# A change to a kernel

A Trainium2 kernel in raw Bass. Each change is traced through the code before it is run; then its result is given, and at the end why.

## The inputs

The reference program's inputs, by name, type and shape:

~~~text
x: float32 [4, 512, 256]
ctx_1024: float32 [4, 512, 256]
L0_xattn_Wq: float32 [256, 32]
L0_xattn_bq: float32 [32]
L0_xattn_Wk: float32 [256, 32]
L0_xattn_bk: float32 [32]
L0_xattn_Wv: float32 [256, 32]
L0_xattn_bv: float32 [32]
L0_xattn_Wo: float32 [32, 256]
L0_xattn_bo: float32 [256]
L0_ffn_ln_gamma: float32 [256]
L0_ffn_ln_beta: float32 [256]
L0_ffn_Wr: float32 [8, 256]
L0_ffn_W12: float32 [8, 2048, 256]
L0_ffn_W3: float32 [8, 256, 1024]
L1_xattn_Wq: float32 [256, 256]
L1_xattn_bq: float32 [256]
L1_xattn_Wkv: float32 [256, 512]
L1_xattn_bkv: float32 [512]
L1_xattn_Wout: float32 [256, 256]
L1_xattn_bout: float32 [256]
L1_ffn_gate_w: float32 [15, 256]
L1_ffn_fc1_w: float32 [15, 512, 256]
L1_ffn_fc1_b: float32 [15, 512]
L1_ffn_geglu_mult: float32 [15, 256]
L1_ffn_fc2_w: float32 [15, 256, 256]
L1_ffn_fc2_b: float32 [15, 256]
L1_ffn_s_fc1_w: float32 [1024, 256]
L1_ffn_s_fc1_b: float32 [1024]
L1_ffn_s_geglu_mult: float32 [512]
L1_ffn_s_fc2_w: float32 [256, 512]
L1_ffn_s_fc2_b: float32 [256]
~~~

## The kernel

This version passes the check below. Parts that the changes do not touch are left out, as marked.

~~~python
from contextlib import ExitStack
import concourse.bass as bass
from concourse import mybir
F32 = mybir.dt.float32
F32R = mybir.dt.float32r
BF16 = mybir.dt.bfloat16
I32 = mybir.dt.int32
U32 = mybir.dt.uint32
ALU = mybir.AluOpType
ACT = mybir.ActivationFunctionType
AX = mybir.AxisListType
P = 128
BATCH, SEQ, D = 4, 512, 256
TOK = BATCH * SEQ
NT = TOK // P
TPB = SEQ // P
KD = D // P
EPS = 1e-5
HP = 16
GH = 4
VW = 32
Q_TERMS = (0, 0, 0, 1, 1, 2)
# ... lines 23 to 28 stand in the diff
TILES1 = (TOK * K1 + E1 * (P - 1)) // P
FAR = 1 << 20
# ... lines 31 to 33 left out
class Link:
    def __init__(self, eng, sem):
        self.eng, self.sem, self.count = eng, sem, 0
# ... lines 37 to 41 left out
    def sb(name, shape, dt=F32):
        return ctx.enter_context(nc.sbuf_tensor(name, shape, dt))
    def ps(name, shape):
        return ctx.enter_context(nc.psum_tensor(name, shape, F32))
    def sem(name):
        return ctx.enter_context(nc.semaphore(name))
    return sb, ps, sem
class Norm:
    def __init__(self, sb, sem, name):
        self.stats, self.mv, self.dev = sb(f"st{name}", [P, NT, 6]), sb(f"mv{name}", [P, NT, 2]), sb(f"dev{name}", [P, NT])
        self.var_ready, self.dev_done, self.done = sem(f"var_ready{name}"), sem(f"dev_done{name}"), sem(f"done{name}")
def norm_stats(dve, link, ln, src, b):
    for t in range(b * TPB, (b + 1) * TPB):
        ins = dve.bn_stats(ln.stats[:, t, :], src[:, t, :])
    link(ins)
    for t in range(b * TPB, (b + 1) * TPB):
        ins = dve.bn_aggr(ln.mv[:, t, :], ln.stats[:, t, :])
    ins.then_inc(ln.var_ready, 1)
def norm_root(act, env, ln, b):
    act.wait_ge(ln.var_ready, b + 1)
    ts = slice(b * TPB, (b + 1) * TPB)
    act.activation(ln.dev[:, ts], ln.mv[:, ts, 1], ACT.Sqrt, bias=env.eps[:, :]).then_inc(ln.dev_done, 1)
def norm_apply(dve, link, ln, src, dst, b):
    dve.wait_ge(ln.dev_done, b + 1)
    ts = slice(b * TPB, (b + 1) * TPB)
    link(dve.reciprocal(ln.dev[:, ts], ln.dev[:, ts]))
# ... lines 68 to 81 stand in the diff
            for m in (env.ident, env.sums):
                pool.memset(m[:, :], 0.0)
# ... lines 84 to 86 left out
            pool.memset(env.earlier[:, :, :], 1.0).then_inc(const0, 1)
# ... lines 88 to 90 left out
            pool.affine_select(out=env.sums[:, :], in_=env.sums[:, :], compare_op=ALU.not_equal, fill=1.0,
                               base=-HP, pattern=[[-VW, GH]], channel_multiplier=1)
            pool.affine_select(out=env.before[:, :], in_=env.before[:, :], compare_op=ALU.is_gt, fill=0.0,
                               base=0, pattern=[[1, P]], channel_multiplier=-1)
            pool.affine_select(out=env.earlier[:, :, :], in_=env.earlier[:, :, :], compare_op=ALU.is_gt,
# ... lines 96 to 107 stand in the diff
    L, hd, halves, gpb = lay.name, lay.hd, lay.halves, lay.gpb
    heads, width = lay.heads, lay.heads * HP
    with ExitStack() as ctx:
        sb, ps, sem = scope(nc, ctx)
        ctxT = sb(f"ctxT{L}", [P, KD, TOK])
        XN = sb(f"XN{L}", [P, NT, D])
        XNT = sb(f"XNT{L}", [P, KD, TOK])
# ... lines 115 to 130 stand in the diff
            sem(f"{n}{L}") for n in ("qk_ready", "p1_done", "r1_done", "p2_done", "p3_done"))
        st = env.stacks
        block = ctx.enter_context(nc.Block())
        units = [(w, half, b) for w in "kq" for b in range(BATCH) for half in range(halves)]
        n_k = halves * BATCH
# ... lines 136 to 172 stand in the diff
                for w in "qkv":
                    pool.memset(W[w][:, :, :], 0.0)
                for w in "qk":
                    pool.memset(bias[w][:, :], 0.0)
            pool.memset(bv[:, :], 0.0).then_inc(w_zero, 1)
# ... lines 178 to 187 stand in the diff
        @block.vector
        def _(dve):
            link = Link(dve, chain)
            dve.memset(env.VA[:, 0:lay.groups, :, :], 1.0).then_inc(va_ones, 1)
            def remain(i):
# ... lines 193 to 209 stand in the diff
                    i = b * halves + half
                    remain(i)
                    if i:
                        third(i - 1)
                if b == BATCH - 1:
                    third(n_k - 1)
                if experts:
                    dve.wait_ge(added, (b + 1) * TPB * experts.K)
# ... lines 218 to 227 left out
        def _(act):
            act.wait_ge(va_ones, 1)
            for t in range(NT):
                act.wait_ge(v_ready, t + 1)
                b, kt = divmod(t, TPB)
                dst = env.VA[:, b * gpb:(b + 1) * gpb, kt, :].rearrange("p g (h c) -> p g h c", c=VW)
                src = pv[:, t % 2, 0:width].rearrange("p (g h c) -> p g h c", h=GH, c=HP)
                for g in range(gpb):
                    ins_ = act.copy(dst[:, g, :, 0:HP], src[:, g, :, :])
                ins_.then_inc(v_done, 1)
# ... lines 238 to 250 stand in the diff
                    act.copy(XNT[:, k, b * SEQ:(b + 1) * SEQ], tp[:, k, :]).then_inc(xnt_done, 1)
            for b in range(BATCH):
                for half in range(halves):
                    i = b * halves + half
# ... lines 255 to 261 left out
            for b in range(BATCH):
                if b + 1 < BATCH:
                    turned(b + 1)
                for half in range(halves):
                    i = n_k + b * halves + half
                    first(i)
                    if i > n_k:
                        second(i - 1)
# ... lines 270 to 278 stand in the diff
                    pe.matmul(pv[:, t % 2, 0:width], ctxT[:, k, t * P:(t + 1) * P], W["v"][:, k, :],
                              start=(k == 0), stop=False)
                pe.matmul(pv[:, t % 2, 0:width], env.ones[0:1, :], bv[:, :],
                          start=False, stop=True).then_inc(v_ready, 1)
            def unit(i):
                w, half, b = units[i]
                src = ctxT if w == "k" else XNT
                if i >= 2:
                    pe.wait_ge(r1_done, i - 1)
# ... lines 288 to 291 left out
            def turn(b):
                pe.wait_ge(ln.done, (b + 1) * TPB)
                for k in range(KD):
                    if b:
                        pe.wait_ge(xnt_done, (b - 1) * KD + k + 1)
                    for j in range(TPB):
# ... lines 298 to 306 stand in the diff
                pe.wait_ge(xnt_done, KD * (b + 1))
                for half in range(halves):
                    unit(n_k + b * halves + half)
class Stacks:
    def __init__(self, sb, sem, lay):
# ... lines 312 to 318 stand in the diff
    n, slot, st = r * SLOTS + c, c % SLOTS, env.stacks
    for stack, terms, w in ((st.QS, Q_TERMS, "q"), (st.KS, K_TERMS, "k")):
        for i, part in enumerate(terms):
            sp.dma_start(stack[HP * i:HP * (i + 1), slot, :, :],
                         env.scr[w][part, n, :, :].rearrange("(h d) t -> d h t", d=HP)).then_inc(st.qk_loaded[slot], 16)
def attend(nc, env, ins, lay):
    L, NG = lay.name, lay.groups
    with ExitStack() as ctx:
        sb, ps, sem = scope(nc, ctx)
        st = env.stacks
# ... lines 329 to 345 left out
        block = ctx.enter_context(nc.Block())
# ... lines 347 to 358 left out
        def _(sp):
            def shift(r, c):
                n, slot = r * SLOTS + c, c % SLOTS
                sp.wait_ge(nm_done, n + 1)
# ... lines 363 to 370 stand in the diff
            def step(r, c):
                if not last(r, c, 3):
                    wait(sp, s2_ready, 8 * (r * SLOTS + c))
                    load_stacks(sp, env, r, c + 3)
                if not last(r, c, 1):
                    shift(r, c + 1)
            steps(sp, step)
            load_out_weights(sp, env, ins, lay)
        @block.gpsimd
# ... lines 380 to 385 stand in the diff
        @block.tensor
        def _(pe):
            def maxima(r, c, h, q):
                n, slot = r * SLOTS + c, c % SLOTS
                if h == 0 and q == 0:
                    pe.wait_ge(qk_loaded[slot], loads * (r + c // SLOTS + 1))
# ... lines 392 to 400 left out
            def scores(r, c, h, u):
                n, slot = r * SLOTS + c, c % SLOTS
                if h == 0 and u == 0:
                    pe.wait_ge(nm_loaded[slot], 16 * SHIFT * (r + c // SLOTS + 1))
# ... lines 405 to 471 left out
        def _(act):
# ... lines 473 to 510 left out
        def _(dve):
# ... lines 512 to 561 left out
def softmax_top(dve, link, env, w, E, K, floor):
# ... lines 563 to 569 left out
        ins = dve.max(w.top[:, t, :], w.pr[:, t, :])
    link(ins)
    for t in range(NT):
        ins = dve.max_index(w.idx[:, t, :], w.top[:, t, :], w.pr[:, t, :])
    link(ins)
    link(dve.tensor_copy(w.idf[:, :, :], w.idx[:, :, 0:K].rearrange("p t k -> p k t")))
    for k in range(K):
        ins = dve.tensor_tensor(w.hot[:, k, :, :], env.iota[:, 0:E].unsqueeze(1).to_broadcast(wide),
# ... lines 578 to 583 left out
    src, dst, d = w.all, w.tmp, 1
    while d < NT:
        if 2 * d >= NT:
            dst = w.run[:, 1:NT + 1, :]
        dve.tensor_copy(dst[:, 0:d, :], src[:, 0:d, :])
        link(dve.tensor_tensor(dst[:, d:NT, :], src[:, d:NT, :], src[:, 0:NT - d, :], ALU.add))
        src, dst, d = dst, w.pr if dst is w.tmp else w.tmp, 2 * d
# ... lines 591 to 594 left out
    w.lg, w.ex, w.pr, w.all, w.tmp = (sb(f"{n}{L}", [P, NT, E]) for n in ("lg", "ex", "pr", "all", "tmp"))
# ... lines 596 to 600 left out
    w.slot = sb(f"pos{L}", [P, K, NT])
    return w
def out_projection(pe, env, lay, po, wo_ready, x_done):
    pe.wait_ge(env.wo_loaded, 16 * (lay.gpb * GH + 1))
# ... lines 605 to 612 left out
def load_out_weights(sp, env, ins, lay):
# ... lines 614 to 619 left out
    sp.dma_start(env.WO[HP:HP + 1, 0, :], ins[f"bo{lay.name}"].unsqueeze(0)).then_inc(env.wo_loaded, 16)
def route0(nc, env, ins, lay):
    with ExitStack() as ctx:
        sb, ps, sem = scope(nc, ctx)
        Hn, XF, XFT = sb("H0", [P, NT, D]), sb("XF0", [P, NT, D]), sb("XFT0", [P, KD, TOK])
# ... lines 625 to 627 left out
        w = routing_buffers(sb, "0", E0, K0)
        scaled = sem("scaled0r")
        into = sb("into0", [P, K0, NT], U32)
        po, tp = ps("po0", [P, 2, SEQ]), ps("tp0r", [P, 2, SEQ])
# ... lines 632 to 640 stand in the diff
            sp.dma_start(gamma[:, :], ins["gamma"].partition_broadcast(P)).then_inc(r_loaded, 16)
            sp.dma_start(beta[:, :], ins["beta"].partition_broadcast(P)).then_inc(r_loaded, 16)
            with nc.allow_non_contiguous_dma(reason="a small matrix"):
                sp.dma_start(Wr[:, :, :], ins["WrT"].rearrange("(k p) e -> p k e", p=P)).then_inc(t_loaded, 16)
                sp.dma_start(gammaT[:, :], ins["gamma"].rearrange("(k p) -> p k", p=P)).then_inc(t_loaded, 16)
                sp.dma_start(betaT[:, :], ins["beta"].rearrange("(k p) -> p k", p=P)).then_inc(t_loaded, 16)
            load_weights(sp, ins, env.EW, 0, 0)
        @block.gpsimd
        def _(pool):
            pool.wait_ge(r_loaded, 32)
            for t in range(NT):
                pool.wait_ge(ln2.done, t + 1)
                pool.tensor_tensor(Hn[:, t, :], XF[:, t, :], gamma[:, :], ALU.mult).then_inc(scaled, 1)
                pool.wait_ge(scaled, t + 1)
                pool.tensor_tensor(Hn[:, t, :], Hn[:, t, :], beta[:, :], ALU.add).then_inc(xf_done, 1)
            load_weights_low(pool, env.EW, 0, 0)
            pool.wait_ge(env.filled, FILLS)
            pool.wait_ge(xf_done, NT)
            pool.wait_ge(slots_done, 1)
            for t in range(NT):
                for k in range(K0):
# ... lines 662 to 669 stand in the diff
            def router(b):
                pe.wait_ge(xft_done, (b + 1) * KD)
# ... lines 672 to 677 left out
            for b in range(BATCH):
                pe.wait_ge(ln2.done, (b + 1) * TPB)
                for n in range(b * KD, (b + 1) * KD):
                    if n >= 2:
                        pe.wait_ge(xft_done, n - 1)
# ... lines 683 to 685 left out
                    m.then_inc(tp_ready, 1)
                if b:
                    router(b - 1)
            router(BATCH - 1).then_inc(lg_ready, 1)
            pe.wait_ge(run_done, 1)
            pe.matmul(rk[:, :, :], env.before[:, :], w.all[:, :, :], start=True, stop=False)
            pe.matmul(rk[:, :, :], env.ones[:, :], w.run[:, 0:NT, :], start=False, stop=True).then_inc(rk_ready, 1)
        @block.scalar
        def _(act):
            for b in range(BATCH + 1):
                if b < BATCH:
                    norm_root(act, env, ln1, b)
                if b:
                    norm_root(act, env, ln2, b - 1)
            act.wait_ge(t_loaded, 48)
            for n in range(BATCH * KD):
                t4, k = divmod(n, KD)
                act.wait_ge(tp_ready, n + 1)
                act.activation(XFT[:, k, t4 * SEQ:(t4 + 1) * SEQ], tp[:, n % 2, :], ACT.Identity,
                               bias=betaT[:, k:k + 1], scale=gammaT[:, k:k + 1]).then_inc(xft_done, 1)
            load_weights_high(act, env.EW, 0, 0, range(STAGES))
            act.wait_ge(lg_sub, 1)
            act.activation(w.ex[:, :, :], w.lg[:, :, :], ACT.Exp).then_inc(ex_done, 1)
            load_weights_high(act, env.EW, 0, 0, range(STAGES, PIECES))
        @block.vector
        def _(dve):
# ... lines 712 to 747 left out
WCH = 1024
PIECES = (KD * 2 * FF0 + FF0 // P * D) // WCH
STAGES = 3
class Weights:
    def __init__(self, sb, sem):
        FB = FF0 // P
        self.stage = sb("stage", [P, STAGES, WCH])
        self.w12 = [sb(f"w12{n}", [P, 2, KD, 2 * FF0], F32R) for n in "hl"]
        self.w3 = [sb(f"w3{n}", [P, 2, FB, D], F32R) for n in "hl"]
        self.staged = [sem(f"staged{i}") for i in range(STAGES)]
        self.high_done, self.low_done = sem("w_high_done"), sem("w_low_done")
# ... lines 759 to 767 left out
def load_weights(sp, ins, ew, e, s):
    n12 = KD * 2 * FF0 // WCH
    for c in range(PIECES):
        if not isinstance(e, int) or piece_at(e, c) >= STAGES:
            sp.wait_ge(ew.low_done, piece_at(e, c) - STAGES + 1)
        if c < n12:
            k, f = divmod(c * WCH, 2 * FF0)
            src = ins["W12T"][e].rearrange("(k p) f -> k p f", p=P)[k, :, f:f + WCH]
            dst = ew.stage[:, c % STAGES, :]
        else:
            j = (c - n12) * WCH // D
            src = ins["W3T"][e].rearrange("(j p) d -> p j d", p=P)[:, j:j + WCH // D, :]
            dst = ew.stage[:, c % STAGES, :].rearrange("p (j d) -> p j d", d=D)
        sp.dma_start(dst, src).then_inc(ew.staged[c % STAGES], 16)
def load_weights_high(act, ew, e, s, pieces=range(PIECES)):
# ... lines 783 to 791 left out
def experts0(nc, env, ins):
    NTE = CAP0 // P
    FB = FF0 // P
    HALF = CAP0 // 2
# ... lines 796 to 798 left out
    with ExitStack() as ctx:
        sb, ps, sem = scope(nc, ctx)
        rows = env.ON[:, :, :].rearrange("p g t -> p (g t)")
# ... lines 802 to 808 left out
        x_loaded = [sem(f"x_loaded{i}m0") for i in range(2)]
        tp_ready, xh_done, xst_done, gu_ready, sg_done, hf_done, hh_done, h_done, y_ready, y_done, y_stored = (
            sem(n + "m0") for n in ("tp_ready", "xh_done", "xst_done", "gu_ready", "sg_done", "hf_done", "hh_done",
                                    "h_done", "y_ready", "y_done", "y_stored"))
        block = ctx.enter_context(nc.Block())
# ... lines 814 to 824 left out
        def _(sp):
            def load(r, s):
                sp.dma_start(XS[:, s, :, :], env.xs0[:, :].rearrange("(e n p) d -> e p n d", p=P, n=NTE)[2 * r + s]
                             ).then_inc(x_loaded[s], 16)
            for s in range(2):
                load(0, s)
            def expert(r, s):
                e = 2 * r + s
                if not final(r, s):
                    load_weights(sp, ins, ew, e + 1, 1 - s)
                if not (isinstance(r, int) and r == E0 // 2 - 1):
                    sp.wait_ge(tp_ready, NTE * (e + 1))
                    load(r + 1, s)
                sp.wait_ge(y_done, NTE * (e + 1))
                sp.dma_start(env.ys0[:, :].rearrange("(e n p) d -> e p n d", p=P, n=NTE)[e], YS[:, :, :]
                             ).then_inc(y_stored, 16)
            pairs(sp, expert)
            sp.wait_ge(y_stored, 16 * E0)
        @block.gpsimd
        def _(pool):
            def expert(r, s):
                if not final(r, s):
                    load_weights_low(pool, ew, 2 * r + s + 1, 1 - s)
            pairs(pool, expert)
        @block.tensor
        def _(pe):
# ... lines 851 to 889 left out
        def _(act):
# ... lines 891 to 915 left out
        def _(dve):
            def turn(r, s, i):
                dve.wait_ge(xh_done, (2 * r + s) * NTE + i + 1)
                at = slice(i * P, (i + 1) * P)
                dve.tensor_tensor(XST[1][:, :, at], TP[:, (s * NTE + i) % 2, 0:D].rearrange("p (k c) -> p k c", k=KD),
                                  XST[0][:, :, at].bitcast(F32), ALU.subtract).then_inc(xst_done, 1)
            for i in range(NTE):
                turn(0, 0, i)
            def expert(r, s):
                e = 2 * r + s
                def low(c):
                    half, j = divmod(c, FB)
                    at = slice(half * HALF, (half + 1) * HALF)
                    dve.wait_ge(hh_done, e * CH + c + 1)
                    dve.tensor_tensor(HT[1][:, j, at], HF[:, c % HFS, :], HT[0][:, j, at].bitcast(F32),
                                      ALU.subtract).then_inc(h_done, 1)
# ... lines 932 to 944 left out
                        dve.wait_ge(y_stored, 16 * e)
                    dve.tensor_copy(YS[:, i, :], Y[:, (s * NTE + i) % 2, 0:D]).then_inc(y_done, 1)
# ... lines 947 to 965 stand in the diff
                             ALU.mult, ALU.add).then_inc(added, 1)
def combine(nc, env, ex, out):
# ... lines 968 to 984 stand in the diff
                sp.wait_ge(added, ex.K * (t + 2))
                sp.dma_start(out.rearrange("(t p) d -> p t d", p=P)[:, t:t + 2, :], env.X[:, t:t + 2, :]
                             ).then_inc(sent, 16)
            sp.wait_ge(sent, 16 * (NT // 2))
def route1(nc, env, ins, lay):
    JS = FFS // P
    with ExitStack() as ctx:
        sb, ps, sem = scope(nc, ctx)
        XF, XFT = sb("XF1", [P, NT, D]), sb("XFT1", [P, KD, TOK])
# ... lines 994 to 1000 left out
        sq, many, upto = sb("sq", [P, E1, E1]), sb("many", [P, E1, NT]), sb("upto", [1, TILES1, E1])
        tile_e = sb("tile_e", [1, TILES1])
        GE, AT = sb("GE1", [P, 2, SEQ]), sb("AT1", [P, JS, SEQ])
        pw, pg = ps("pw1", [P, 2, SEQ]), ps("pg1", [P, 4, SEQ])
# ... lines 1005 to 1013 stand in the diff
        block = ctx.enter_context(nc.Block())
        n_small = 8
        @block.sync
        def _(sp):
            with nc.allow_non_contiguous_dma(reason="small matrices and vectors"):
                sp.dma_start(gate[:, :, :], ins["gateT"].rearrange("(k p) e -> p k e", p=P)).then_inc(r_loaded, 16)
                sp.dma_start(s1b[:, :], ins["s_fc1_b"].rearrange("(j p) -> p j", p=P)).then_inc(r_loaded, 16)
                sp.dma_start(smul[:, :], ins["s_mult"].rearrange("(j p) -> p j", p=P)).then_inc(r_loaded, 16)
                sp.dma_start(env.mult[:, :, :], ins["mult"].rearrange("e (k p) -> p e k", p=P)).then_inc(r_loaded, 16)
            sp.dma_start(s2b[:, :], ins["s_fc2_b"].unsqueeze(0)).then_inc(r_loaded, 16)
            sp.dma_start(f2b[:, :], ins["fc2_b"]).then_inc(r_loaded, 16)
            sp.dma_start(s1[:, :, :], ins["s_fc1T"].rearrange("(k p) f -> p k f", p=P)).then_inc(r_loaded, 16)
            sp.dma_start(s2[:, :, :], ins["s_fc2T"].rearrange("(j p) d -> p j d", p=P)).then_inc(r_loaded, 16)
            for k in range(KD):
                sp.dma_start(env.W1[:, k, :, :], ins["fc1T"].rearrange("e (k p) f -> k p e f", p=P)[k]).then_inc(env.w1_loaded, 16)
            sp.wait_ge(wo_ready, NT)
            for k in range(FF1 // P):
                sp.dma_start(env.W2[:, k, :, :], ins["fc2T"].rearrange("e (k p) d -> k p e d", p=P)[k]).then_inc(env.w2_loaded, 16)
        @block.gpsimd
        def _(pool):
            pool.wait_ge(r_loaded, 16 * n_small)
            for j in range(JS):
                pool.tensor_scalar(s2[:, j, :], s2[:, j, :], smul[:, j:j + 1], None, ALU.mult).then_inc(folded, 1)
            pool.wait_ge(slots_done, 1)
            for t in range(NT):
# ... lines 1039 to 1046 stand in the diff
            def router(b):
                pe.wait_ge(xft_done, (b + 1) * KD)
                for t in range(b * TPB, (b + 1) * TPB):
# ... lines 1050 to 1054 left out
            for b in range(BATCH):
                pe.wait_ge(ln1.done, (b + 1) * TPB)
                for n in range(b * KD, (b + 1) * KD):
                    if n >= 2:
                        pe.wait_ge(xft_done, n - 1)
# ... lines 1060 to 1062 left out
                    m.then_inc(tp_ready, 1)
                if b:
                    router(b - 1)
            router(BATCH - 1).then_inc(lg_ready, 1)
# ... lines 1067 to 1108 left out
        def _(act):
# ... lines 1110 to 1118 left out
            def gelu(c):
                for j in range(JS):
# ... lines 1121 to 1124 left out
                    act.activation(GE[:, i % 2, :], pg[:, 2 * (i % 2) + 1, :], ACT.Gelu,
                                   bias=s1b[:, JS + j:JS + j + 1]).then_inc(ge_done, 1)
# ... lines 1127 to 1137 left out
        def _(dve):
# ... lines 1139 to 1204 left out
def experts1(nc, env, ins):
    KF = FF1 // P
    with ExitStack() as ctx:
        sb, ps, sem = scope(nc, ctx)
# ... lines 1209 to 1222 left out
        block = ctx.enter_context(nc.Block())
# ... lines 1224 to 1236 left out
        def _(sp):
            sp.dma_start(B1[:, :, :], ins["fc1_b"].partition_broadcast(P)).then_inc(w_loaded, 16)
            def step(r, c):
                j = r * DEEP + c
                if not (isinstance(r, int) and j < DEEP):
                    sp.wait_ge(xt_ready, j - DEEP + 1)
                sp.dma_start(XS[:, c, :], xs_tiles[j]).then_inc(xs_loaded[c], 16)
            steps(sp, step)
        @block.gpsimd
        def _(pool):
            def step(r, c):
                j = r * DEEP + c
                pool.wait_ge(y_done, j + 1)
                pool.dma_start(ys_tiles[j], YS[:, c, :]).then_inc(y_stored[c], 16)
            steps(pool, step)
            for c in range(DEEP):
                pool.wait_ge(y_stored[c], 16 * ((TILES1 - c + DEEP - 1) // DEEP))
# ... lines 1254 to 1305 left out
        def _(act):
# ... lines 1307 to 1330 left out
        def _(dve):
            dve.wait_ge(w_loaded, 16)
            def bias(r, c):
# ... lines 1334 to 1358 left out
def recycle(nc):
    used = sorted(s if isinstance(s, int) else s.num for s in nc.released_uncleared_semaphores)
    with nc.Block() as block:
        @block.gpsimd
        def _(pool):
            first = 0
            for i in range(1, len(used) + 1):
                if i == len(used) or used[i] != used[i - 1] + 1:
                    pool.sem_clear(range(used[first], used[i - 1] + 1))
                    first = i
class Layer:
    def __init__(self, name, heads, hd, scale):
        self.name, self.heads, self.hd, self.scale = name, heads, hd, scale
        self.gpb = heads // GH
        self.groups = BATCH * self.gpb
        self.halves = heads * HP // P
def program(nc, ins, out):
    lay0 = Layer("0", 8, 4, (D / 8) ** -0.5)
    lay1 = Layer("1", 16, 16, 16 ** -0.5)
    env = Work()
    with ExitStack() as ctx:
        sb, ps, sem = scope(nc, ctx)
        env.X = sb("X", [P, NT, D])
        env.ident, env.ones, env.before = (sb(n, [P, P]) for n in ("ident", "ones", "before"))
        env.sums = sb("sums", [P, GH])
        env.earlier, env.iota = sb("earlier", [P, E1, E1]), sb("iota", [P, TILES1])
        env.slot0, env.wt0 = sb("slot0", [P, K0, NT], U32), sb("wt0", [P, K0, NT])
# ... lines 1386 to 1400 stand in the diff
            env.wo_zero, env.wo_loaded = sem(f"wo_zero{lay.name}"), sem(f"wo_loaded{lay.name}")
            with ExitStack() as values:
                vsb, _, vsem = scope(nc, values)
                env.stacks = Stacks(vsb, vsem, lay)
# ... lines 1405 to 1411 stand in the diff
            sb, _, sem = scope(nc, first)
            attention(sb, sem, lay0)
# ... lines 1414 to 1417 left out
        with ExitStack() as second:
            sb, _, sem = scope(nc, second)
            attention(sb, sem, lay1, ex0)
# ... lines 1421 to 1427 left out
def kernel(**a):
# ... lines 1429 to 1448 left out
    ins, feeds = {}, {}
    for name, v in arrays.items():
        v = np.ascontiguousarray(v)
        feeds[f"in_{name}"] = v
        ins[name] = nc.dram_tensor(f"in_{name}", v.shape, mybir.dt.from_np(v.dtype), kind="ExternalInput").ap()
# ... lines 1454 to 1457 left out
~~~

## The check

Each version is built for the chip and then run in the instruction-level simulator with its race detector on. The run must end, and the outputs must be finite and agree with the reference within bounds. A version can fail by a data race, a semaphore race, a deadlock, NaN or inf, wrong values, a read of memory that it has not written, or a refusal by the build. The simulator fills memory that was never written with NaN and refuses most reads of bytes that still belong to an earlier tile.

## Change 1, to the kernel above

~~~diff
--- before.py
+++ after.py
@@ -23,6 +23,7 @@
 K_TERMS = (0, 1, 2, 0, 1, 0)
 ROWS = HP * len(Q_TERMS)
 SHIFT = 2
+PB = 4
 SLOTS = 4
 E0, K0, FF0, CAP0 = 8, 2, 1024, 640
 E1, K1, FF1, FFS = 15, 3, 256, 512
@@ -68,14 +69,11 @@
     for t in range(b * TPB, (b + 1) * TPB):
         dve.tensor_scalar(dst[:, t, :], src[:, t, :], ln.mv[:, t, 0:1], ln.dev[:, t:t + 1],
                           ALU.subtract, ALU.mult).then_inc(ln.done, 1)
-def setup(nc, env, ins):
+def setup(nc, env):
     with ExitStack() as ctx:
         sb, ps, sem = scope(nc, ctx)
         const0 = sem("su_const0")
         block = ctx.enter_context(nc.Block())
-        @block.sync
-        def _(sp):
-            sp.dma_start(env.X[:, :, :], ins["x"].rearrange("(t p) d -> p t d", p=P)).then_inc(env.x_loaded, 16)
         @block.gpsimd
         def _(pool):
             pool.memset(env.zeros[:, :], 0.0)
@@ -96,12 +94,11 @@
                                fill=0.0, base=0, pattern=[[1, E1], [-1, E1]], channel_multiplier=0)
             pool.iota(env.iota[:, :], [[1, TILES1]], base=0, channel_multiplier=0,
                       allow_small_or_imprecise_dtypes=True)
-def fill_slots(pool, env):
-    for dram, rows in ((env.xs0, E0 * CAP0), (env.xs1, TILES1 * P)):
-        for r in range(0, rows, ZROWS):
-            k = min(ZROWS, rows - r)
-            pool.dma_start(dram[r:r + k, :].rearrange("(p a) d -> p (a d)", p=P),
-                           env.zeros[:, 0:k * D // P]).then_inc(env.filled, 16)
+def fill_slots(pool, env, n):
+    pieces = [(dram[r:min(r + ZROWS, rows), :], min(ZROWS, rows - r))
+              for dram, rows in ((env.xs0, E0 * CAP0), (env.xs1, TILES1 * P)) for r in range(0, rows, ZROWS)]
+    for dst, k in pieces[2 * n:2 * n + 2]:
+        pool.dma_start(dst.rearrange("(p a) d -> p (a d)", p=P), env.zeros[:, 0:k * D // P]).then_inc(env.filled, 16)
 ZROWS = 1024
 FILLS = 16 * (-(-E0 * CAP0 // ZROWS) - (-TILES1 * P // ZROWS))
 def project(nc, env, ins, lay, experts=None):
@@ -115,16 +112,16 @@
         W = {w: sb(f"w{w}{L}", [P, KD, width]) for w in "qkv"}
         bias = {w: sb(f"b{w}{L}", [P, halves]) for w in "qk"}
         bv = sb(f"bv{L}", [1, width])
-        parts = sb(f"parts{L}", [P, 2, 3, SEQ], BF16)
+        parts = env.stacks.parts
         rest = sb(f"rest{L}", [P, 2, SEQ])
         ln = Norm(sb, sem, f"p{L}")
         YG = sb(f"YG{L}p", [P, GDEEP, D])
         tp = ps(f"tp{L}", [P, 2, SEQ])
         pv = ps(f"pv{L}", [P, 2, SEQ])
         pq = ps(f"pq{L}", [P, 2, SEQ])
-        w_zero, w_loaded, ctx_loaded = sem(f"w_zero{L}"), sem(f"w_loaded{L}"), sem(f"ctx_loaded{L}")
+        w_zero, w_loaded = sem(f"w_zero{L}"), {w: sem(f"w{w}_loaded{L}") for w in "qkv"}
+        ctx_loaded = [sem(f"ctx_loaded{b}{L}") for b in range(BATCH)]
         chain, va_ones, added = sem(f"chain{L}"), sem(f"va_ones{L}"), sem(f"added{L}p")
-        gathered = [sem(f"gathered{i}p{L}") for i in range(GDEEP if experts else 0)]
         tp_ready, xnt_done = sem(f"tp_ready{L}"), sem(f"xnt_done{L}")
         v_ready, v_done = sem(f"v_ready{L}"), sem(f"v_done{L}")
         qk_ready, p1_done, r1_done, p2_done, p3_done = (
@@ -136,37 +133,45 @@
         ahead = env.stacks.ahead
         @block.sync
         def _(sp):
-            sp.dma_start(ctxT[:, :, :], ins["ctxT"].rearrange("(k p) t -> p k t", p=P)).then_inc(ctx_loaded, 16)
+            def load_ctx(b):
+                at = slice(b * SEQ, (b + 1) * SEQ)
+                sp.dma_start(ctxT[:, :, at], ins["ctxT"].rearrange("(k p) t -> p k t", p=P)[:, :, at]
+                             ).then_inc(ctx_loaded[b], 16)
+            load_ctx(0)
             sp.wait_ge(w_zero, 1)
-            for w in "qkv":
+            for w in "vkq":
                 src = ins[f"W{w}{L}"].rearrange("(k p) (h d) -> k p h d", p=P, d=hd)
                 for k in range(KD):
                     dst = W[w][:, k, :].rearrange("p (h d) -> p h d", d=HP)[:, :, 0:hd]
-                    sp.dma_start(dst, src[k]).then_inc(w_loaded, 16)
-            for w in "qk":
+                    sp.dma_start(dst, src[k]).then_inc(w_loaded[w], 16)
                 src = ins[f"b{w}{L}"]
-                if hd == HP:
+                if w == "v":
+                    sp.dma_start(bv[0:1, :].rearrange("o (h d) -> o h d", d=HP)[:, :, 0:hd],
+                                 src.rearrange("(o h d) -> o h d", o=1, d=hd)).then_inc(w_loaded[w], 16)
+                    for b in range(1, BATCH):
+                        load_ctx(b)
+                    if not experts:
+                        sp.dma_start(env.X[:, :, :], ins["x"].rearrange("(t p) d -> p t d", p=P)).then_inc(env.x_loaded, 16)
+                elif hd == HP:
                     with nc.allow_non_contiguous_dma(reason="a small bias"):
-                        sp.dma_start(bias[w][:, :], src.rearrange("(f p) -> p f", p=P)).then_inc(w_loaded, 16)
+                        sp.dma_start(bias[w][:, :], src.rearrange("(f p) -> p f", p=P)).then_inc(w_loaded[w], 16)
                 else:
                     for h in range(heads):
                         with nc.allow_non_contiguous_dma(reason="a small bias"):
                             sp.dma_start(bias[w][HP * h:HP * h + hd, 0:1],
-                                         src[hd * h:hd * h + hd].unsqueeze(1)).then_inc(w_loaded, 16)
-            sp.dma_start(bv[0:1, :].rearrange("o (h d) -> o h d", d=HP)[:, :, 0:hd],
-                         ins[f"bv{L}"].rearrange("(o h d) -> o h d", o=1, d=hd)).then_inc(w_loaded, 16)
+                                         src[hd * h:hd * h + hd].unsqueeze(1)).then_inc(w_loaded[w], 16)
             for i, (w, half, b) in enumerate(units):
                 sp.wait_ge(p3_done, i + 1)
                 first = b * gpb + half * (P // (GH * HP))
                 dst = env.scr[w][:, first:first + 2, :, :].rearrange("s g r t -> (g r) s t")
-                sp.dma_start(dst, parts[:, i % 2, :, :]).then_inc(st.stored[i % 2], 16)
+                sp.dma_start(dst, parts[:, i % PB, :, :]).then_inc(st.stored[i % PB], 16)
                 if i == n_k + 2:
-                    for j in range(2):
-                        sp.wait_ge(st.stored[j], 16 * (n_k // 2 + 1))
+                    for j in range(PB):
+                        sp.wait_ge(st.stored[j], 16 * (n_k // PB + (1 if j < 2 else 0)))
                 for n in range(ahead):
                     if i == n_k + 2 + 2 * n:
                         load_stacks(sp, env, 0, n)
-        weights = 16 * (3 * KD + 1 + (2 if hd == HP else 2 * heads))
+        weights = {w: 16 * (KD + (heads if w in "qk" and hd != HP else 1)) for w in "qkv"}
         @block.gpsimd
         def _(pool):
             if hd != HP:
@@ -178,10 +183,7 @@
             pool.memset(env.WO[:, :, :], 0.0).then_inc(env.wo_zero, 1)
             if experts:
                 for n in range(NT * experts.K):
-                    gather(pool, experts, YG, gathered, added, n)
-            else:
-                pool.wait_ge(ctx_loaded, 16)
-                fill_slots(pool, env)
+                    gather(pool, env, experts, YG, added, n)
             pool.wait_ge(env.wo_zero, 1)
             pool.memset(st.KS[ROWS:ROWS + 32, :, :, :], 1.0).then_inc(st.shift_ones, 1)
             pool.wait_ge(st.shift_ones, 1)
@@ -193,17 +195,17 @@
                 w, half, b = units[i]
                 dve.wait_ge(p1_done, i + 1)
                 if i >= 2:
-                    dve.wait_ge(p2_done, i - 1)
+                    dve.wait_ge(p3_done, i - 1)
                 dve.scalar_tensor_tensor(rest[:, i % 2, :], pq[:, i % 2, :], bias[w][:, half:half + 1],
-                                         parts[:, i % 2, 0, :], ALU.add, ALU.subtract).then_inc(r1_done, 1)
+                                         parts[:, i % PB, 0, :], ALU.add, ALU.subtract).then_inc(r1_done, 1)
             def third(i):
                 dve.wait_ge(p2_done, i + 1)
-                dve.tensor_tensor(parts[:, i % 2, 2, :], rest[:, i % 2, :], parts[:, i % 2, 1, :],
+                dve.tensor_tensor(parts[:, i % PB, 2, :], rest[:, i % 2, :], parts[:, i % PB, 1, :],
                                   ALU.subtract).then_inc(p3_done, 1)
             for b in range(BATCH):
                 if experts:
                     for n in range(b * TPB * experts.K, (b + 1) * TPB * experts.K):
-                        add_gathered(dve, env, experts, YG, gathered, added, n)
+                        add_gathered(dve, env, experts, YG, added, n)
                 elif b == 0:
                     dve.wait_ge(env.x_loaded, 16)
                 for half in range(halves):
@@ -238,13 +240,13 @@
             def first(i):
                 w, half, b = units[i]
                 act.wait_ge(qk_ready, i + 1)
-                if i >= 2:
-                    act.wait_ge(st.stored[i % 2], 16 * (i // 2))
-                act.activation(parts[:, i % 2, 0, :], pq[:, i % 2, :], ACT.Identity,
+                if i >= PB:
+                    act.wait_ge(st.stored[i % PB], 16 * (i // PB))
+                act.activation(parts[:, i % PB, 0, :], pq[:, i % 2, :], ACT.Identity,
                                bias=bias[w][:, half:half + 1]).then_inc(p1_done, 1)
             def second(i):
                 act.wait_ge(r1_done, i + 1)
-                act.copy(parts[:, i % 2, 1, :], rest[:, i % 2, :]).then_inc(p2_done, 1)
+                act.copy(parts[:, i % PB, 1, :], rest[:, i % 2, :]).then_inc(p2_done, 1)
             def turned(b):
                 for k in range(KD):
                     act.wait_ge(tp_ready, b * KD + k + 1)
@@ -270,9 +272,10 @@
             second(len(units) - 1)
         @block.tensor
         def _(pe):
-            pe.wait_ge(ctx_loaded, 16)
-            pe.wait_ge(w_loaded, weights)
+            pe.wait_ge(w_loaded["v"], weights["v"])
             for t in range(NT):
+                if t % TPB == 0:
+                    pe.wait_ge(ctx_loaded[t // TPB], 16)
                 if t >= 2:
                     pe.wait_ge(v_done, t - 1)
                 for k in range(KD):
@@ -298,9 +301,11 @@
                         m = pe.transpose(tp[:, k, j * P:(j + 1) * P], XN[:, b * TPB + j, k * P:(k + 1) * P],
                                          env.ident[:, :])
                     m.then_inc(tp_ready, 1)
+            pe.wait_ge(w_loaded["k"], weights["k"])
             for i in range(n_k):
                 unit(i)
             turn(0)
+            pe.wait_ge(w_loaded["q"], weights["q"])
             for b in range(BATCH):
                 if b + 1 < BATCH:
                     turn(b + 1)
@@ -312,7 +317,8 @@
         L = lay.name
         self.ahead = lay.halves
         self.QS, self.KS = (sb(f"{n}{L}", [P, SLOTS, GH, SEQ], BF16) for n in ("QS", "KS"))
-        self.stored = [sem(f"stored{i}{L}") for i in range(2)]
+        self.parts = sb(f"parts{L}", [P, PB, 3, SEQ], BF16)
+        self.stored = [sem(f"stored{i}{L}") for i in range(PB)]
         self.qk_loaded = [sem(f"qk_loaded{i}{L}") for i in range(SLOTS)]
         self.shift_ones = sem(f"shift_ones{L}")
 def load_stacks(sp, env, r, c):
@@ -363,8 +369,8 @@
                 for i in range(SHIFT):
                     sp.dma_start(QS[ROWS + i:ROWS + i + 1, slot, :, :].rearrange("o h (q t) -> o (h q) t", t=P),
                                  NM[:, c % 2, i, :]).then_inc(nm_loaded[slot], 16)
-            for j in range(2):
-                sp.wait_ge(st.stored[j], 16 * BATCH * lay.halves)
+            for j in range(PB):
+                sp.wait_ge(st.stored[j], 16 * 2 * BATCH * lay.halves // PB)
             for n in range(st.ahead, SLOTS - 1):
                 load_stacks(sp, env, 0, n)
             shift(0, 0)
@@ -380,6 +386,8 @@
         def _(pool):
             def step(r, c):
                 n = r * SLOTS + c
+                if lay.groups <= 2 * SLOTS:
+                    fill_slots(pool, env, n)
                 wait(pool, pv_ready, n - 1)
                 pool.tensor_copy(VG[:, c % 2, :, :], env.VA[:, n, :, :]).then_inc(vg_ready, 1)
             steps(pool, step)
@@ -632,9 +640,9 @@
         lgp, rk = ps("lgp0", [P, NT, E0]), ps("rk0", [P, NT, E0])
         wo_ready, x_done, chain, xf_done, r_loaded, t_loaded = (sem(n + "0r") for n in (
             "wo_ready", "x_done", "chain", "xf_done", "r_loaded", "t_loaded"))
-        tp_ready, xft_done, lg_ready, lg_sub, ex_done, run_done, rk_ready, slots_done, scattered = (
+        tp_ready, xft_done, lg_ready, lg_sub, ex_done, run_done, rk_ready, slots_done = (
             sem(n + "0r") for n in ("tp_ready", "xft_done", "lg_ready", "lg_sub", "ex_done", "run_done", "rk_ready",
-                                    "slots_done", "scattered"))
+                                    "slots_done"))
         block = ctx.enter_context(nc.Block())
         @block.sync
         def _(sp):
@@ -662,8 +670,8 @@
                     pool.indirect_dma_start(
                         out=env.xs0[:, :], out_offset=bass.IndirectOffsetOnAxis(ap=into[:, k, t:t + 1], axis=0),
                         in_=Hn[:, t, :], in_offset=None, bounds_check=E0 * CAP0 - 1, oob_is_err=False,
-                    ).then_inc(scattered, 16)
-            pool.wait_ge(scattered, 16 * NT * K0)
+                    ).then_inc(env.scattered, 16)
+            pool.wait_ge(env.scattered, 16 * NT * K0)
         @block.tensor
         def _(pe):
             out_projection(pe, env, lay, po, wo_ready, x_done)
@@ -947,19 +955,19 @@
             pairs(dve, expert)
 GDEEP = 8
 class Slots:
-    def __init__(self, K, rows, slot, weight):
-        self.K, self.rows, self.slot, self.weight = K, rows, slot, weight
-def gather(pool, ex, YG, gathered, added, n):
+    def __init__(self, K, rows, slot, weight, earlier):
+        self.K, self.rows, self.slot, self.weight, self.earlier = K, rows, slot, weight, earlier
+def gather(pool, env, ex, YG, added, n):
     t, k = divmod(n, ex.K)
     if n >= GDEEP:
         pool.wait_ge(added, n - GDEEP + 1)
     pool.indirect_dma_start(
         out=YG[:, n % GDEEP, :], out_offset=None, in_=ex.rows[:, :],
         in_offset=bass.IndirectOffsetOnAxis(ap=ex.slot[:, k, t:t + 1], axis=0),
-    ).then_inc(gathered[n % GDEEP], 16)
-def add_gathered(dve, env, ex, YG, gathered, added, n):
+    ).then_inc(env.gathered[n % GDEEP], 16)
+def add_gathered(dve, env, ex, YG, added, n):
     t, k = divmod(n, ex.K)
-    dve.wait_ge(gathered[n % GDEEP], 16 * (n // GDEEP + 1))
+    dve.wait_ge(env.gathered[n % GDEEP], 16 * ((ex.earlier + n) // GDEEP + 1))
     if k:
         dve.wait_ge(added, n)
     dve.scalar_tensor_tensor(env.X[:, t, :], YG[:, n % GDEEP, :], ex.weight[:, k, t:t + 1], env.X[:, t, :],
@@ -968,17 +976,16 @@
     with ExitStack() as ctx:
         sb, ps, sem = scope(nc, ctx)
         YG = sb("YGc", [P, GDEEP, D])
-        gathered = [sem(f"gathered{i}c") for i in range(GDEEP)]
         added, sent = sem("addedc"), sem("sentc")
         block = ctx.enter_context(nc.Block())
         @block.gpsimd
         def _(pool):
             for n in range(NT * ex.K):
-                gather(pool, ex, YG, gathered, added, n)
+                gather(pool, env, ex, YG, added, n)
         @block.vector
         def _(dve):
             for n in range(NT * ex.K):
-                add_gathered(dve, env, ex, YG, gathered, added, n)
+                add_gathered(dve, env, ex, YG, added, n)
         @block.sync
         def _(sp):
             for t in range(0, NT, 2):
@@ -1005,9 +1012,9 @@
         lgp, rk = ps("lgp1", [P, NT, E1]), ps("rk1", [P, NT + 1, E1])
         wo_ready, x_done, chain, xf_done, r_loaded, chain_p = (sem(n + "1r") for n in (
             "wo_ready", "x_done", "chain", "xf_done", "r_loaded", "chain_p"))
-        tp_ready, xft_done, lg_ready, lg_sub, ex_done, run_done, rk_ready, slots_done, scattered = (
+        tp_ready, xft_done, lg_ready, lg_sub, ex_done, run_done, rk_ready, slots_done = (
             sem(n + "1r") for n in ("tp_ready", "xft_done", "lg_ready", "lg_sub", "ex_done", "run_done", "rk_ready",
-                                    "slots_done", "scattered"))
+                                    "slots_done"))
         gs_ready, ge_done, at_done, comb_done, ct_ready, ct_done, ys_ready, shared_done, folded = (
             sem(n + "1r") for n in ("gs_ready", "ge_done", "at_done", "comb_done", "ct_ready", "ct_done", "ys_ready",
                                     "shared_done", "folded"))
@@ -1039,8 +1046,8 @@
                 for k in range(K1):
                     pool.indirect_dma_start(
                         out=env.xs1[:, :], out_offset=bass.IndirectOffsetOnAxis(ap=env.slot1[:, k, t:t + 1], axis=0),
-                        in_=XF[:, t, :], in_offset=None).then_inc(scattered, 16)
-            pool.wait_ge(scattered, 16 * NT * K1)
+                        in_=XF[:, t, :], in_offset=None).then_inc(env.scattered, 16)
+            pool.wait_ge(env.scattered, 16 * NT * (K0 + K1))
         @block.tensor
         def _(pe):
             out_projection(pe, env, lay, pw, wo_ready, x_done)
@@ -1386,15 +1393,17 @@
         env.slot1, env.wt1 = sb("slot1", [P, K1, NT], U32), sb("wt1", [P, K1, NT])
         env.eps = sb("eps", [P, 1])
         env.WO = sb("WO", [P, max(lay0.gpb, lay1.gpb), D])
-        env.x_loaded, env.filled = sem("x_loaded"), sem("filled")
+        env.x_loaded = sem("x_loaded")
+        env.filled, env.scattered = sem("filled"), sem("scattered")
+        env.gathered = [sem(f"gathered{i}") for i in range(GDEEP)]
         env.expert = sb("expert", [1, TILES1], I32)
         env.mult = sb("mult", [P, E1, FF1 // P])
         def dram(name, shape, dt=F32):
             return nc.dram_tensor(name, shape, dt, kind="Internal").ap()
         env.xs0, env.ys0 = dram("xs0", [E0 * CAP0, D]), dram("ys0", [E0 * CAP0, D])
         env.xs1, env.ys1 = dram("xs1", [TILES1 * P, D]), dram("ys1", [TILES1 * P, D])
-        ex0 = Slots(K0, env.ys0, env.slot0, env.wt0)
-        ex1 = Slots(K1, env.ys1, env.slot1, env.wt1)
+        ex0 = Slots(K0, env.ys0, env.slot0, env.wt0, 0)
+        ex1 = Slots(K1, env.ys1, env.slot1, env.wt1, NT * K0)
         def attention(sb, sem, lay, experts=None):
             env.scr = {w: dram(f"scr{w}{lay.name}", [3, lay.groups, GH * HP, SEQ], BF16) for w in "qk"}
             env.ON = sb(f"ON{lay.name}", [P, lay.groups, SEQ])
@@ -1405,7 +1414,7 @@
                 env.VA = vsb(f"VA{lay.name}", [P, lay.groups, TPB, GH * VW])
                 if lay is lay0:
                     env.zeros = vsb("zeros", [P, ZROWS * D // P])
-                    setup(nc, env, ins)
+                    setup(nc, env)
                 project(nc, env, ins, lay, experts)
                 attend(nc, env, ins, lay)
         with ExitStack() as first:
~~~

### Trace

1. Hunks in order.
- `PB = 4` is added.
- `setup` loses its sync block, the load of `env.X`.
- `fill_slots` takes `n` and issues pieces 2n and 2n+1.
- `project`: `parts` comes from `env.stacks`; `w_loaded` becomes three semaphores and `ctx_loaded` four; the local `gathered` goes.
- Sync: loads run v, k, q; ctxT comes in four slices; X is loaded after v; stores use `i % PB`.
- Pool: the fill leaves `project`.
- Vector and scalar: `parts` indices mod 4, a `p3_done` wait in `remain`, a new `stored` wait in `first`.
- Tensor: separate weight and context waits.
- `Stacks` gains `parts` and four `stored`.
- `attend`: new `stored` totals; fills run in the pool steps.
- `scattered` and `gathered` move to `env`, with cumulative counts; `Slots` gains `earlier`.

2. Does X arrive before it is read? Layer 0 has `experts` None, so sync issues the load with `x_loaded` +16. DVE reaches `dve.wait_ge(env.x_loaded, 16)` at b = 0 before its norm reads. Sync needs only `w_zero` before this load, and pool raises that after its memsets. No cycle forms, and the later blocks read X after DVE has passed the wait.

3. Weight counts. v: KD = 2 matrices plus `bv` = 3 DMAs, 48 = 16*(2+1). k in layer 0: 2 + 8 single-head biases = 10, 160 = 16*(2+8). k in layer 1 (hd 16): 2+1, 48. q is the same as k. Each wait asks for the full total of its own semaphore, so partial increments of several DMAs cannot satisfy it early. ACT reads `bias[w]` only after `qk_ready`, raised by PE after `w_loaded[w]`; DVE follows `p1_done`. The K units read all of ctxT: the v loop waited for `ctx_loaded[0..3]` at t = 0, 4, 8, 12, ahead of them in PE order.

4. Ring of `parts`, layer 0 (n_k = 4, 8 units). Units 0..3 write slots 0..3 with no wait. Unit 4 waits `stored[0]` >= 16, the store of unit 0. Unit 7 waits `stored[3]` >= 16. Layer 1: unit 8 waits `stored[0]` >= 32 (units 0, 4); unit 15 waits `stored[3]` >= 48 (3, 7, 11). `second(i)` follows `first(i)` on ACT, and `third(i)` follows `p2_done`, so all three planes of a slot are behind that wait.

5. `rest` still has two slots. `remain(2)` needs `p3_done` >= 1. Is `third(0)` issued by then? DVE runs remain(0), remain(1), third(0), remain(2): yes. remain(7) needs 6, meaning third(5), issued after remain(6). `third(i-2)` itself followed `p2_done`, so ACT's read of that slot is finished as well. PE overwrites `pq` only after `r1_done`, and `remain` waited for `p1_done`, so both readers of the bank are covered.

6. The early-load wait, at i = n_k + 2. Layer 0, i = 6: stores of units 0..6 have been issued. j = 0, 1 want 32 (units 0,4 and 1,5); j = 2, 3 want 16 (units 2 and 3). Could unit 6's store fill part of j = 2's 16? The Trainium skill's DMA page warns that two DMAs in flight on one semaphore can do that. Unit 6 was stored only after `p3_done` 7, hence after `first(6)` had waited `stored[2]` >= 16, so unit 2 had landed in full. Layer 1, i = 10: j = 0, 1 want 48 (0,4,8 and 1,5,9), j = 2, 3 want 32 (2,6 and 3,7); unit 10 was gated on 32 in the same way. All K units plus q units n_k and n_k+1 are covered. Group 0, and group 1 in layer 1 (ahead = 2), come from q unit n_k, which is included. Nothing that sync is waiting for comes from a later store, so it does not hang.

7. `attend`: `16 * 2 * BATCH * lay.halves // PB` is 32 in layer 0 (8 units over 4) and 64 in layer 1 (16 over 4). Exact.

8. Fill pieces. xs0: 5120/1024 = 5. TILES1 = 8049 // 128 = 62, so xs1 has 7936 rows: 8 pieces, the last of 768 rows, 1536 columns of `zeros`. Thirteen pieces; layer 0 has 8 groups, n = 0..7, slices [0:2] to [12:14] cover all, and n = 7 is empty. 13*16 = 208 = `FILLS`. Layer 1 has 16 groups and the Python condition skips it. Must `n` be an integer? The body of `steps` is left out; the condition `lay.groups <= 2 * SLOTS` fits two rounds with both ends peeled, but that cannot be confirmed from the printed lines.

9. Is `zeros` reused while a fill reads it? The fills issue in `attend` and `filled` is waited for in `route0`, after Hn writes and `load_weights_low`. `zeros` now sits at 32+12+16 = 60 KiB from the values base. The release without an intervening `filled` wait already stood in the earlier version, at 48 KiB, but that closes nothing here. What differs is time: the last fill issues at step 6, after `pv_ready` of earlier groups, with groups 6 and 7 and the block's end still to run. Each 1 MiB moves in about 3 to 6 µs by the skill's figures. The printed lines give no `filled` wait before `route0` writes, and the placement of `env.EW` is left out. This remains a possible race, not a shown one. Destination order is firm: scatters wait for 208, and xs1 is used in later blocks.

10. Space in layer 1's `project`. Program-level buffers 24192; ON 32768; QS and KS 32768; parts 12288; VA 32768; ctxT, XN, XNT 49152; W 6144; biases and bv 1040; rest 4096; norm 576; YG 8192. Total 203984 against about 208 KiB, about 9000 spare. `attend` grows by 12 KiB on a base of 134784; its own buffers are left out, but 78208 bytes remain for them.

11. Cumulative semaphores. `scattered`: route0 adds 16*32 = 512 and waits 512; route1 adds 768 and waits 16*16*5 = 1280. `gathered`: layer 1's project makes 32 gathers, 4 per semaphore, last wait 64. In `combine`, n = 0 waits 16*(32//8+1) = 80 and n = 47 waits 16*(79//8+1) = 160; actual 64+6*16 = 160. `earlier` = 32 is a multiple of 8, so the slot index stays aligned. Within each block, each reuse is behind `added`. These live at program scope, outside what `recycle` collects.

12. Weighing. Every printed count agrees, and no wait lacks its increment. The riskiest new access is the overwriting of `parts` four units later, closed by `act.wait_ge(st.stored[i % PB], 16 * (i // PB))`. The residual risks are the late reads of `zeros` against `route0`'s buffers, unseen space in `attend`, and the hidden `steps`. The forecast is that the version passes, with a data race on `zeros` as the likeliest alternative.

Verdict before the run: it passes the check (chance of passing: 80 in 100).

### Result

The version passed the check.

## Why change 1 passed

A near version failed with a semaphore race:

~~~text
SemaphoreRace: Pool (I-12743) drains, which waits for semaphore $182 gathered3c to reach 608, the software DGE's count for the DMAs it queued on it, but the semaphore is at 96 after being decremented or cleared without a dma_reset: on hardware Pool is still waiting (dma_reset the semaphore before clearing it).
~~~

From that version to this one (the hunks that bear on the fault; 4 others are left out):

~~~diff
--- before.py
+++ after.py
@@ -123,5 +123,4 @@
         ctx_loaded = [sem(f"ctx_loaded{b}{L}") for b in range(BATCH)]
         chain, va_ones, added = sem(f"chain{L}"), sem(f"va_ones{L}"), sem(f"added{L}p")
-        gathered = [sem(f"gathered{i}p{L}") for i in range(GDEEP if experts else 0)]
         tp_ready, xnt_done = sem(f"tp_ready{L}"), sem(f"xnt_done{L}")
         v_ready, v_done = sem(f"v_ready{L}"), sem(f"v_done{L}")
@@ -642,7 +641,7 @@
         wo_ready, x_done, chain, xf_done, r_loaded, t_loaded = (sem(n + "0r") for n in (
             "wo_ready", "x_done", "chain", "xf_done", "r_loaded", "t_loaded"))
-        tp_ready, xft_done, lg_ready, lg_sub, ex_done, run_done, rk_ready, slots_done, scattered = (
+        tp_ready, xft_done, lg_ready, lg_sub, ex_done, run_done, rk_ready, slots_done = (
             sem(n + "0r") for n in ("tp_ready", "xft_done", "lg_ready", "lg_sub", "ex_done", "run_done", "rk_ready",
-                                    "slots_done", "scattered"))
+                                    "slots_done"))
         block = ctx.enter_context(nc.Block())
         @block.sync
@@ -672,6 +671,6 @@
                         out=env.xs0[:, :], out_offset=bass.IndirectOffsetOnAxis(ap=into[:, k, t:t + 1], axis=0),
                         in_=Hn[:, t, :], in_offset=None, bounds_check=E0 * CAP0 - 1, oob_is_err=False,
-                    ).then_inc(scattered, 16)
-            pool.wait_ge(scattered, 16 * NT * K0)
+                    ).then_inc(env.scattered, 16)
+            pool.wait_ge(env.scattered, 16 * NT * K0)
         @block.tensor
         def _(pe):
@@ -966,8 +965,8 @@
         out=YG[:, n % GDEEP, :], out_offset=None, in_=ex.rows[:, :],
         in_offset=bass.IndirectOffsetOnAxis(ap=ex.slot[:, k, t:t + 1], axis=0),
-    ).then_inc(gathered[n % GDEEP], 16)
-def add_gathered(dve, env, ex, YG, gathered, added, n):
+    ).then_inc(env.gathered[n % GDEEP], 16)
+def add_gathered(dve, env, ex, YG, added, n):
     t, k = divmod(n, ex.K)
-    dve.wait_ge(gathered[n % GDEEP], 16 * (n // GDEEP + 1))
+    dve.wait_ge(env.gathered[n % GDEEP], 16 * ((ex.earlier + n) // GDEEP + 1))
     if k:
         dve.wait_ge(added, n)
@@ -978,5 +977,4 @@
         sb, ps, sem = scope(nc, ctx)
         YG = sb("YGc", [P, GDEEP, D])
-        gathered = [sem(f"gathered{i}c") for i in range(GDEEP)]
         added, sent = sem("addedc"), sem("sentc")
         block = ctx.enter_context(nc.Block())
@@ -1015,7 +1013,7 @@
         wo_ready, x_done, chain, xf_done, r_loaded, chain_p = (sem(n + "1r") for n in (
             "wo_ready", "x_done", "chain", "xf_done", "r_loaded", "chain_p"))
-        tp_ready, xft_done, lg_ready, lg_sub, ex_done, run_done, rk_ready, slots_done, scattered = (
+        tp_ready, xft_done, lg_ready, lg_sub, ex_done, run_done, rk_ready, slots_done = (
             sem(n + "1r") for n in ("tp_ready", "xft_done", "lg_ready", "lg_sub", "ex_done", "run_done", "rk_ready",
-                                    "slots_done", "scattered"))
+                                    "slots_done"))
         gs_ready, ge_done, at_done, comb_done, ct_ready, ct_done, ys_ready, shared_done, folded = (
             sem(n + "1r") for n in ("gs_ready", "ge_done", "at_done", "comb_done", "ct_ready", "ct_done", "ys_ready",
@@ -1049,6 +1047,6 @@
                     pool.indirect_dma_start(
                         out=env.xs1[:, :], out_offset=bass.IndirectOffsetOnAxis(ap=env.slot1[:, k, t:t + 1], axis=0),
-                        in_=XF[:, t, :], in_offset=None).then_inc(scattered, 16)
-            pool.wait_ge(scattered, 16 * NT * K1)
+                        in_=XF[:, t, :], in_offset=None).then_inc(env.scattered, 16)
+            pool.wait_ge(env.scattered, 16 * NT * (K0 + K1))
         @block.tensor
         def _(pe):
@@ -1396,5 +1394,7 @@
         env.eps = sb("eps", [P, 1])
         env.WO = sb("WO", [P, max(lay0.gpb, lay1.gpb), D])
-        env.x_loaded, env.filled = sem("x_loaded"), sem("filled")
+        env.x_loaded = sem("x_loaded")
+        env.filled, env.scattered = sem("filled"), sem("scattered")
+        env.gathered = [sem(f"gathered{i}") for i in range(GDEEP)]
         env.expert = sb("expert", [1, TILES1], I32)
         env.mult = sb("mult", [P, E1, FF1 // P])
@@ -1403,6 +1403,6 @@
         env.xs0, env.ys0 = dram("xs0", [E0 * CAP0, D]), dram("ys0", [E0 * CAP0, D])
         env.xs1, env.ys1 = dram("xs1", [TILES1 * P, D]), dram("ys1", [TILES1 * P, D])
-        ex0 = Slots(K0, env.ys0, env.slot0, env.wt0)
-        ex1 = Slots(K1, env.ys1, env.slot1, env.wt1)
+        ex0 = Slots(K0, env.ys0, env.slot0, env.wt0, 0)
+        ex1 = Slots(K1, env.ys1, env.slot1, env.wt1, NT * K0)
         def attention(sb, sem, lay, experts=None):
             env.scr = {w: dram(f"scr{w}{lay.name}", [3, lay.groups, GH * HP, SEQ], BF16) for w in "qk"}
~~~

The easiest place to break was the reuse of a semaphore id by Pool's software-DGE DMAs. `recycle` clears released ids with `pool.sem_clear`, and the message states the rule: the software DGE keeps its own count for a semaphore, and a clear without a dma_reset leaves that count standing.

In the near version $182 was `gathered3c`. `combine` queues 48 gathers over 8 semaphores, so 6 * 16 = 96, the value reported. The expected 608 is 512 more. `route0` adds 16 * 16 * 2 = 512 to its local `scattered`, so $182 likely held `scattered0r` earlier; the message does not name that owner.

Here `env.scattered` and `env.gathered` are created in `program`'s outer scope, so they are not released and cleared between phases. Their waits then have to be cumulative: `env.scattered` reaches 512, then 1280 through `16 * NT * (K0 + K1)`; each `env.gathered` reaches 64, then 160 through `16 * ((ex.earlier + n) // GDEEP + 1)` with `earlier` = 32.

The kernel before the change also had local `scattered` and `gathered` semaphores and passed. Likely no id with an old software-DGE count was reused harmfully there; the numbering is not printed. The pass settles nothing about the chip.

The trace in hindsight. The forecast was right. Step 11 decided it: it recounted 512, 1280, 64, 80 and 160 correctly and noted "outside what `recycle` collects". It never said why a clear would do harm, so the real risk was only half closed.

Step 10 says attend "grows by 12 KiB on a base of 134784"; 134784 already holds the 12288 bytes of `parts`, so the base was 122496. Its 203984 and 78208 recount.

Step 8's integer `n` rested on the left-out body of `steps`; the build and run settle it. Step 9's `zeros` doubt rested on unseen placements; the simulator reported no race, and the chip stays open. The unseen space in `attend` did fit.

To carry over. When a change adds or moves semaphores in a kernel that clears and reuses their ids, list each semaphore that Pool's software-DGE DMAs increment and check whether its id is cleared without a dma_reset and used again by such DMAs. Where it is kept alive instead, recount every later wait cumulatively.
